# A change to a kernel

A Trainium2 kernel in raw Bass. Each change is traced through the code before it is run; then its result is given, and at the end why.

## The inputs

The reference program's inputs, by name, type and shape:

~~~text
x: float32 [8, 56, 256]
ctx_2048: float32 [8, 1500, 256]
mask_BxS2_ff1: float32 [8, 1500]
L0_xattn_Wq: float32 [256, 2048]
L0_xattn_Wk: float32 [256, 512]
L0_xattn_Wv: float32 [256, 512]
L0_xattn_Wo: float32 [2048, 256]
L0_xattn_q_norm_w: float32 [128]
L0_xattn_k_norm_w: float32 [128]
L0_ffn_gate_w: float32 [256, 8]
L0_ffn_w_gate: float32 [8, 256, 176]
L0_ffn_w_up: float32 [8, 256, 176]
L0_ffn_w_down: float32 [8, 176, 256]
L0_ffn_sw_gate: float32 [256, 352]
L0_ffn_sw_up: float32 [256, 352]
L0_ffn_sw_down: float32 [352, 256]
L1_xattn_Wq: float32 [256, 256]
L1_xattn_bq: float32 [256]
L1_xattn_Wk: float32 [256, 256]
L1_xattn_bk: float32 [256]
L1_xattn_Wv: float32 [256, 256]
L1_xattn_bv: float32 [256]
L1_xattn_Wqf: float32 [64, 16]
L1_xattn_Wkf: float32 [64, 16]
L1_xattn_Wo: float32 [256, 256]
L1_xattn_bo: float32 [256]
L1_ffn_router_weight: float32 [8, 256]
L1_ffn_gate_up_proj: float32 [8, 352, 256]
L1_ffn_down_proj: float32 [8, 256, 176]
L1_ffn_sh_gate_w: float32 [704, 256]
L1_ffn_sh_up_w: float32 [704, 256]
L1_ffn_sh_down_w: float32 [256, 704]
L1_ffn_shared_gate_w: float32 [1, 256]
~~~

## The kernel

This version passes the check below. Parts that the changes do not touch are left out, as marked.

~~~python
from contextlib import ExitStack
import concourse.bass as bass
from concourse import mybir
F32 = mybir.dt.float32
F32R = mybir.dt.float32r
ALU = mybir.AluOpType
ACT = mybir.ActivationFunctionType
AX = mybir.AxisListType.X
B = 8
S = 56
D = 256
DC = D // 128
NTOK = B * S
TT = 4
TP = NTOK // TT
SK = 1500
KC = 3
CH = SK // KC
KT = 12
KP = SK // KT
TPC = KT // KC
NH = 16
HD = 128
# ... lines 24 to 44 left out
def wait(eng, sem, value):
    if isinstance(value, int) and value <= 0:
        return
    eng.wait_ge(sem, value)
# ... lines 49 to 61 left out
    def sb(self, name, shape, dt=F32):
        return self.ctx.enter_context(self.nc.sbuf_tensor(f"{self.name}_{name}", shape, dt))
    def ps(self, name, shape):
        return self.ctx.enter_context(self.nc.psum_tensor(f"{self.name}_{name}", shape, F32))
    def sem(self, name):
        self.sems.append(self.nc.alloc_semaphore(f"{self.name}_{name}"))
        return self.sems[-1]
# ... lines 69 to 72 left out
def layernorm_transposed(nc, name, x, xnT, ident, halves=None):
    with ExitStack() as ctx:
# ... lines 75 to 81 left out
        eps = p.sb("eps", [128, 1])
# ... lines 83 to 89 left out
        def _(dve):
            nc.vector.memset(eps[:], 0.0).then_inc(var_done, 1)
# ... lines 92 to 97 left out
            nc.vector.tensor_scalar(var[:], mv[:, :, 1], LN_EPS, None, ALU.add).then_inc(var_done, 1)
# ... lines 99 to 103 left out
            nc.vector.tensor_scalar(tmp[:], tmp[:], -0.5, 1.5, ALU.mult, ALU.add).then_inc(newton, 1)
# ... lines 105 to 120 left out
        def _(act):
            nc.scalar.preload_act_table_set(LN_EXP)
            act.wait_ge(var_done, 2)
            nc.scalar.activation(rstd[:], var[:], ACT.Ln, bias=eps[0:TP, 0:1]).then_inc(guess_done, 1)
            act.wait_ge(guess_done, 1)
            nc.scalar.activation(rstd[:], rstd[:], ACT.Exp, scale=-0.5, bias=eps[0:TP, 0:1]).then_inc(guess_done, 1)
# ... lines 127 to 139 left out
def sums_and_queries(nc, kv, qT, q0, raw, ct, kk, wk0, wv0, a, ident):
    with ExitStack() as ctx:
# ... lines 142 to 165 left out
        raw_q = p.sb("raw_q", [128, DC, 2 * HD])
        wq = [p.sb(f"wq{i}", [128, DC, 2 * HD], F32R) for i in range(2)]
        raw_a = p.sb("raw_a", [128, DC, G * HD])
        nw = p.sb("nw", [128, 3])
        eps = p.sb("eps", [128, 1])
        mean_mat = p.sb("mean_mat", [128, 128], F32R)
        work = p.sb("work", [128, 2, CH])
        sq = [p.sb(f"sq{i}", [128, 2, NTOK], F32R) for i in range(2)]
# ... lines 174 to 177 left out
        proj = p.ps("proj", [128, 512])
        mean = p.ps("mean", [128, 512])
# ... lines 180 to 195 left out
        proj_done, proj_free, sq_done, sq_hi, sq_lo, mean_done, mean_free, rs_done = (p.sem(s) for s in (
            "proj_done", "proj_free", "sq_done", "sq_hi", "sq_lo", "mean_done", "mean_free", "rs_done"))
        kproj_done, ksq_done, kmean_done, kmean_free, krs_done, k_full, k_hi, k_lo, q0_hi, q0_lo = (
            p.sem(s) for s in ("kproj_done", "ksq_done", "kmean_done", "kmean_free", "krs_done", "k_full", "k_hi",
                               "k_lo", "q0_hi", "q0_lo"))
# ... lines 201 to 228 left out
        def _(sp):
            def load(i, c):
                wait(sp, t_lo, (i - 1) * KC + c + 1)
                src = a["ctxT"][one(context(i)), :, c * CH:(c + 1) * CH]
                sp.dma_start(raw[:, c], src.rearrange("a (k p) n -> p (a k) n", p=128)).then_inc(loaded[c], 16)
            def load_heads(pair):
                wait(sp, q_lo, pair)
                y = bass.ds(pair * 2 * HD, 2 * HD) if not isinstance(pair, int) else \
                    slice(pair * 2 * HD, (pair + 1) * 2 * HD)
# ... lines 238 to 263 left out
        def _(pe):
            def keys(i, c, m):
                wait(pe, t_lo, i * KC + c + 1)
                wait(pe, ks_lo, 4 * (i * KC + c) + 2 * m)
                for k in range(DC):
                    last = mm3(nc, keys_ps[:, 0:CH], wk[0][:, k, m * 128:(m + 1) * 128],
# ... lines 270 to 280 left out
            def features(i, t):
                c, n = divmod(t, TPC)
                y = slice(n * KP, (n + 1) * KP)
                for half in range(2):
                    wait(pe, ks_lo, 4 * (i * KC + c) + 2 * (half + 1))
                    wait(pe, (kp_low, kp_high)[half], i * KT + t)
                    for g in range(2):
                        z = slice(g * D, (g + 1) * D)
                        for w in (1, 0):
                            last = nc.tensor.matmul(feat[0:KP, half, z], ks[:, c, 2 * half + g, y], f2[:, w, :],
                                                    start=(w == 1), stop=(w == 0), skip_group_check=True)
                    last.then_inc(feat_done, 1)
            def add(i, g):
# ... lines 294 to 315 left out
            def turn_x():
                for c, bank in enumerate((proj, mean)):
# ... lines 318 to 323 left out
            def project(h, k, pair):
# ... lines 325 to 327 left out
                y = slice(k * HD, (k + 1) * HD)
                for c in range(DC):
                    last = mm3(nc, proj[:, 0:NTOK], wq[0][:, c, y], wq[1][:, c, y], xnT[0][:, c, :], xnT[1][:, c, :],
                               c == 0, c == DC - 1)
                last.then_inc(proj_done, 1)
            def mean_square(h, k):
                wait(pe, sq_lo, h + 1)
                wait(pe, mean_free, h + 1)
                for half in (1, 0):
                    last = nc.tensor.matmul(mean[:, 0:NTOK], mean_mat[:], sq[half][:, k, :],
                                            start=(half == 1), stop=(half == 0))
                last.then_inc(mean_done, 1)
            def key_project(n):
# ... lines 341 to 344 left out
                c, y = n // 2, slice(n % 2 * HD, (n % 2 + 1) * HD)
                for d in range(DC):
                    last = mm3(nc, (proj, keys_ps)[n % 2][:, 0:CH], wk0[0][:, d, y], wk0[1][:, d, y],
                               ct[0][:, c, d, :], ct[1][:, c, d, :], d == 0, d == DC - 1)
                last.then_inc(kproj_done, 1)
            def key_mean(n):
                pe.wait_ge(ksq_done, n + 1)
                wait(pe, kmean_free, n)
                nc.tensor.matmul(mean[:, 0:CH], mean_mat[:].bitcast(F32), work[:, n % 2, :],
                                 start=True, stop=True).then_inc(kmean_done, 1)
            def step(i, first, last):
                for t in range(KT):
                    values(i, t)
                    features(i, t)
                    if t % GROUP == GROUP - 1:
                        if t >= GROUP:
                            add(i, t // GROUP - 1)
                        elif not first:
                            add(i - 1, NG - 1)
# ... lines 364 to 385 left out
            add(B - 1, NG - 1)
# ... lines 387 to 389 left out
        def _(act):
# ... lines 391 to 394 left out
            def keys(i, c, m):
                wait(act, k_done, 2 * (i * KC + c) + m + 1)
                wait(act, feat_done, 2 * ((i - 1) * KT + TPC * (c + 1)))
                for h in range(2):
                    y = slice(64 * h, 64 * (h + 1))
                    nc.scalar.activation(ks[0:64, c, 2 * m + h, :], keys_ps[y, 0:CH], ACT.Identity,
                                         bias=bk[y, m:m + 1]).then_inc(ks_hi, 1)
# ... lines 402 to 410 left out
            def square(h, k):
                wait(act, proj_done, h + 1)
                nc.scalar.activation(work[:, k, 0:NTOK], proj[:, 0:NTOK], ACT.Square, bias=zero[:, 0:1]).then_inc(sq_done, 1)
            def root(h, k):
                wait(act, mean_done, h + 1)
                nc.scalar.activation(work[:, k, 0:NTOK], mean[:, 0:NTOK], ACT.Ln, bias=eps[:, 0:1]).then_inc(mean_free, 1)
                wait(act, mean_free, h + 2)
                nc.scalar.activation(work[:, k, 0:NTOK], work[:, k, 0:NTOK], ACT.Exp, scale=-0.5, bias=zero[:, 0:1])\
# ... lines 419 to 422 left out
            def key_square(n):
                act.wait_ge(kproj_done, n + 1)
                wait(act, k_lo, n - 1)
                nc.scalar.activation(work[:, n % 2, :], (proj, keys_ps)[n % 2][:, 0:CH], ACT.Square,
                                     bias=zero[:, 0:1]).then_inc(ksq_done, 1)
            def key_root(n):
                act.wait_ge(kmean_done, n + 1)
                nc.scalar.activation(work[:, n % 2, :], mean[:, 0:CH], ACT.Ln, bias=eps[:, 0:1]).then_inc(kmean_free, 1)
                act.wait_ge(kmean_free, n + 1)
                nc.scalar.activation(work[:, n % 2, :], work[:, n % 2, :], ACT.Exp, scale=-0.5, bias=zero[:, 0:1])\
                    .then_inc(krs_done, 1)
            def step(i, first, last):
                for t in range(KT):
# ... lines 436 to 438 left out
                    nc.scalar.activation(kp[:, t % RING, 0:512], feat[0:KP, 0, :], ACT.Relu,
                                         bias=zero[0:KP, 0:1]).then_inc(kp_low, 1)
# ... lines 441 to 476 left out
            nc.scalar.activation(rstd[:], var[:], ACT.Ln, bias=zero[0:TP, 0:1]).then_inc(guess_done, 1)
            act.wait_ge(guess_done, 1)
            nc.scalar.activation(rstd[:], rstd[:], ACT.Exp, scale=-0.5, bias=zero[0:TP, 0:1]).then_inc(guess_done, 1)
# ... lines 480 to 484 left out
            for c in range(DC):
                act.wait_ge(turned_done, c + 1)
                nc.scalar.activation(xnT[0][:, c, :], (proj, mean)[c][:, 0:NTOK], ACT.Copy).then_inc(x_hi, 1)
# ... lines 488 to 493 left out
        def _(dve):
            def keys(i, c, m):
                for h in range(2):
                    y = slice(64 * h, 64 * (h + 1))
                    wait(dve, ks_hi, 4 * (i * KC + c) + 2 * m + h + 1)
                    nc.vector.scalar_tensor_tensor(ks[64:128, c, 2 * m + h, :], keys_ps[y, 0:CH],
                                                   bk[y, m:m + 1], ks[0:64, c, 2 * m + h, :].bitcast(F32),
                                                   ALU.add, ALU.subtract).then_inc(ks_lo, 1)
            def read_blocks(i):
# ... lines 503 to 510 left out
                for n in range(2):
                    r = slice(64 * n, 64 * (n + 1))
                    wait(dve, tmp_done, 2 * i + n + 1)
                    nc.vector.tensor_tensor(to[r, :, 0:HE], tmp[r], src[r, :, 0:HE], ALU.add).then_inc(kv_done, 1)
            def round_square(h, k):
                wait(dve, sq_done, h + 1)
                nc.vector.tensor_copy(sq[0][:, k, :], work[:, k, 0:NTOK]).then_inc(sq_hi, 1)
            def normalise(h, k):
                wait(dve, rs_done, h + 1)
                to = qT[:, one(h), :].rearrange("p a n -> p (a n)")
                nc.vector.scalar_tensor_tensor(to, proj[:, 0:NTOK], nw[:, 2:3], work[:, k, 0:NTOK],
                                               ALU.mult, ALU.mult).then_inc(proj_free, 1)
            def split_first_queries(half):
                dve.wait_ge(proj_free, NH + 1)
                for y in (slice(0, NH // 2), slice(NH // 2, NH)):
                    if half == 0:
# ... lines 527 to 531 left out
            def key_normalise(n):
                dve.wait_ge(krs_done, n + 1)
                nc.vector.tensor_tensor(work[:, n % 2, :], (proj, keys_ps)[n % 2][:, 0:CH], work[:, n % 2, :],
                                        ALU.mult).then_inc(k_full, 1)
                dve.wait_ge(k_full, n + 1)
                nc.vector.tensor_copy(kk[:, n // 2, n % 2, :], work[:, n % 2, :]).then_inc(k_hi, 1)
            def sharpen():
# ... lines 539 to 543 left out
                nc.vector.tensor_scalar(guess[:], guess[:], -0.5, 1.5, ALU.mult, ALU.add).then_inc(newton, 1)
# ... lines 545 to 547 left out
            def step(i, first, last):
                for t in range(KT):
# ... lines 550 to 571 left out
                    if first and t == 5:
                        dve.wait_ge(nw_loaded, 32)
                        nc.vector.scalar_tensor_tensor(nw[:, 2:3], nw[:, 0:1], HD ** -0.5, nw[:, 1:2],
# ... lines 575 to 578 left out
            nc.vector.memset(eps[:], RMS_EPS).then_inc(set0, 1)
            nc.vector.memset(mean_mat[:].bitcast(F32), 1.0 / HD).then_inc(set0, 1)
# ... lines 581 to 593 left out
            nc.vector.tensor_scalar(var[:], mv[:, :, 1], LN_EPS, None, ALU.add).then_inc(var_done, 1)
            dve.wait_ge(w_hi, 2)
            nc.vector.tensor_tensor(wv[1][:], raw_w[:, 1], wv[0][:].bitcast(F32), ALU.subtract).then_inc(w_lo, 1)
            sharpen()
            for t in range(TT):
                nc.vector.tensor_scalar(xn[:, t, :], x[:, t, :], mv[:, t, 0:1], rstd[:, t:t + 1],
                                        ALU.subtract, ALU.mult).then_inc(xn_done, 1)
            dve.wait_ge(f_hi_done, 1)
            nc.vector.tensor_tensor(f2[0:64, 1, :], fmap[0:64, :], f2[0:64, 0, :].bitcast(F32),
                                    ALU.subtract).then_inc(f_split, 1)
            dve.wait_ge(const_loaded, 32)
            dve.wait_ge(set0, 5)
            keys(0, 0, 0)
            for c in range(DC):
                dve.wait_ge(x_hi, c + 1)
                nc.vector.tensor_tensor(xnT[1][:, c, :], (proj, mean)[c][:, 0:NTOK], xnT[0][:, c, :].bitcast(F32),
                                        ALU.subtract).then_inc((proj_free, mean_free)[c], 1)
            keys(0, 0, 1)
            dve.wait_ge(m_loaded, 16)
            run_peeled(dve, step)
            key_normalise(NK - 1)
            read_blocks(B - 1)
            dve.wait_ge(q0_lo, 2)
            dve.wait_ge(kv_done, 4 * B)
            dve.wait_ge(proj_free, NH + 1)
        @block.gpsimd
        def _(pool):
            def split(i, c):
                wait(pool, t_hi, i * KC + c + 1)
                nc.gpsimd.tensor_tensor(ct[1][:, c], raw[:, c], ct[0][:, c].bitcast(F32), ALU.subtract).then_inc(t_lo, 1)
            def split_heads(pair):
                wait(pool, q_hi, pair + 1)
                nc.gpsimd.tensor_tensor(wq[1][:], raw_q[:], wq[0][:].bitcast(F32), ALU.subtract).then_inc(q_lo, 1)
            def split_square(h, k):
                wait(pool, sq_hi, h + 1)
                nc.gpsimd.tensor_tensor(sq[1][:, k, :], work[:, k, 0:NTOK], sq[0][:, k, :].bitcast(F32),
                                        ALU.subtract).then_inc(sq_lo, 1)
            def split_a(w, n):
                pool.wait_ge(a_hi, n + 1)
                nc.gpsimd.tensor_tensor(w[1][:], raw_a[:], w[0][:].bitcast(F32), ALU.subtract).then_inc(a_lo, 1)
            def key_low(n):
                pool.wait_ge(k_hi, n + 1)
                nc.gpsimd.tensor_tensor(kk[:, n // 2, 2 + n % 2, :], work[:, n % 2, :],
                                        kk[:, n // 2, n % 2, :].bitcast(F32), ALU.subtract).then_inc(k_lo, 1)
            def step(i, first, last):
                for t in range(KT):
                    if t % GROUP == 0:
                        wait(pool, sums_done, NG * i + t // GROUP - 1)
                    nc.gpsimd.tensor_tensor(vs[:, t % RING, :, HE:RV],
                                            masks[:, one(context(i) * KT + t), :].to_broadcast([KP, NH, 1]),
                                            zeros[:], ALU.add).then_inc(v_mask, 1)
                    if last and t > FIRST_KEYS_AT:
                        key_low(t - FIRST_KEYS_AT - 1)
                    for k, h in queries_at(i, last, t, SQUARE_AT):
                        split_square(h, k)
                    for which in split_at(i, last, t):
                        split(*which)
                    if first and t == 1:
                        split_heads(0)
                    if not last and t == KT - 1:
                        split_heads(i + 1)
                    if first and t == 3:
                        split_a(wk0, 0)
                    if first and t == 10:
                        split_a(wv0, 1)
            nc.gpsimd.memset(fmap[:], 0.0).then_inc(fmap_set, 1)
            identity(nc, pool, ident[:], 128, ident_zero, ident_done)
            nc.gpsimd.memset(zeros[:], 0.0).then_inc(zeros_set, 1)
            pool.wait_ge(zeros_set, 1)
            pool.wait_ge(t_hi, 1)
            nc.gpsimd.tensor_tensor(ct[1][:, 0, 1, :], raw[:, 0, 1, :], ct[0][:, 0, 1, :].bitcast(F32),
                                    ALU.subtract).then_inc(t_lo, 1)
            split(0, 1)
            pool.wait_ge(m_loaded, 16)
            run_peeled(pool, step)
            key_low(NK - 1)
            pool.wait_ge(a_lo, 2)
            pool.wait_ge(k_lo, NK)
def softmax_attention(nc, qT, rz, ctx_dram, ctxT_dram, wk, wv, raw_t, ct, kk, q, ident):
    with ExitStack() as ctx:
        p = Phase(nc, ctx, "att")
# ... lines 675 to 681 stand in the diff
        nmx = p.sb("nmx", [TP, 4])
        z = p.sb("z", [TP, NJ, KC])
        zsum = p.sb("zsum", [TP, NJ])
        pT = [p.sb(f"pT{i}", [KP, 3, QU], F32R) for i in range(2)]
        cs = [p.sb(f"cs{i}", [128, DC, QU], F32R) for i in range(2)]
        eps = p.sb("eps", [128, 2])
        proj = p.ps("proj", [128, 2, 512])
        mean = p.ps("mean", [128, 512])
        ring = p.ps("ring", [128, 3, 512])
        csum = p.ps("csum", [128, 2, 512])
        eps_set = p.sem("eps_set")
# ... lines 693 to 698 stand in the diff
        ring_full, ring_free = p.sem("ring_full"), p.sem("ring_free")
        nmx_done, exp_done, rz_done = (p.sem(s) for s in ("nmx_done", "exp_done", "rz_done"))
        pT_hi, pv_done, cs_hi, cs_lo = (p.sem(s) for s in ("pT_hi", "pv_done", "cs_hi", "cs_lo"))
        out_full, out_free, zsum_done = p.sem("out_full"), p.sem("out_free"), p.sem("zsum_done")
        block = ctx.enter_context(nc.Block())
        NE = 3 + KC
        NS = 2 * KC
        NSC = 4 * KC
        NR = NSC + KT
        PIECES = DC * KC
        FIRST_ROWS = ((), range(0, 3), range(3, 6), range(6, KT))
        SEQ = [(0, 0), (0, 1), (1, 0), (1, 1), (0, 2), (0, 3), (1, 2), (1, 3), (0, 4), (0, 5), (1, 4), (1, 5)]
        SPLIT_AT = {2: 0, 4: 1, 5: 2, 8: 3, 9: 4, 11: 5}
        @block.sync
        def _(sp):
            def load_t(b):
                wait(sp, t_lo, (b - 1) * PIECES)
                for c in range(KC):
                    y = slice(c * CH, (c + 1) * CH)
                    src = ctxT_dram[bass.ds(b, 1), :, y] if not isinstance(b, int) else ctxT_dram[b:b + 1, :, y]
                    sp.dma_start(raw_t[:, c], src.rearrange("a (k p) n -> p (a k) n", p=128)).then_inc(t_loaded[c], 16)
            def load_n(b):
                for half in range(2):
                    wait(sp, n_lo, (b - 1) * KT + (half + 1) * (KT // 2))
                    rows = slice(half * (SK // 2), (half + 1) * (SK // 2))
                    src = ctx_dram[bass.ds(b, 1), rows, :] if not isinstance(b, int) else ctx_dram[b:b + 1, rows, :]
                    sp.dma_start(raw_n[:, half], src.rearrange("a (j p) c -> p (a j) c", p=KP))\
                        .then_inc(n_loaded[half], 16)
            load_n(0)
            load_t(1)
            load_n(1)
            with sp.Fori(2, B) as b:
                load_t(b)
                load_n(b)
        @block.tensor
        def _(pe):
            def key_step(b, u, part, i):
                n = (2 * b + u - 1) * NS + i
                c, g = i // 2, 2 * u + i % 2
                if part == 0:
                    if u == 0 and i % 2 == 0:
                        wait(pe, t_lo, (b - 1) * PIECES + DC * (c + 1))
                    wait(pe, k_full, n - 1)
                    for d in range(DC):
                        last = mm3(nc, proj[:, i % 2, 0:CH], wk[0][:, d, g * HD:(g + 1) * HD],
                                   wk[1][:, d, g * HD:(g + 1) * HD], ct[0][:, c, d, :], ct[1][:, c, d, :], d == 0, d == DC - 1)
                    last.then_inc(proj_done, 1)
                else:
                    wait(pe, sq_lo, n + 1)
# ... lines 748 to 757 stand in the diff
                wait(pe, out_free, 2 * b + u)
                for gi in range(2):
                    w = slice((2 * u + gi) * HD, (2 * u + gi + 1) * HD)
                    x = slice(gi * QG, (gi + 1) * QG)
                    for i in range(DC):
                        last = mm3(nc, mean[:, x], wv[0][:, i, w], wv[1][:, i, w],
                                   cs[0][:, i, x], cs[1][:, i, x], i == 0, i == DC - 1)
                last.then_inc(out_full, 1)
            def scores(b, u):
                for j in range(4):
                    gi = j // 2
                    for c in range(KC):
                        r = (2 * b + u) * NR + j * KC + c
                        if j % 2 == 0:
                            wait(pe, k_lo, (2 * b + u - 1) * NS + 2 * c + gi + 1)
                        if u == 0 and j == 0 and c == 0:
                            wait(pe, q_lo, 2 * b)
                        wait(pe, ring_free, r - 2)
                        h = 8 * u + 2 * j
                        mm3(nc, ring[0:TP, c, 0:CH], q[0][:, h:h + 2, :], q[1][:, h:h + 2, :],
                            kk[:, c, gi, :], kk[:, c, 2 + gi, :],
                            True, True).then_inc(ring_full, 1)
            def unit(b, u, keys, before):
                def turn(t):
                    if t % TPC == 0:
                        wait(pe, exp_done, (2 * b + u) * NE + 3 + t // TPC + 1)
                    wait(pe, ring_free, (2 * b + u) * NR + NSC + t - 2)
                    for j in range(4):
                        last = nc.tensor.transpose(ring[0:KP, t % 3, j * TP:(j + 1) * TP],
                                                   pr[:, j, t * KP:(t + 1) * KP], ident[0:TP, 0:TP])
                    last.then_inc(ring_full, 1)
                if keys:
                    key_step(*keys, *SEQ[0])
                    key_step(*keys, *SEQ[1])
                turn(0)
                turn(1)
                if before:
                    output(*before)
                for t in range(KT):
                    if t + 2 < KT:
                        turn(t + 2)
                    wait(pe, ring_free, (2 * b + u) * NR + NSC + t + 1)
                    if u == 0:
                        wait(pe, n_lo, b * KT + t + 1)
                    if t == 0:
                        wait(pe, cs_lo, (2 * b + u) * DC)
                    for i in range(DC):
                        last = mm3(nc, csum[:, i, 0:QU], cn[0][:, t, i * 128:(i + 1) * 128],
                                   cn[1][:, t, i * 128:(i + 1) * 128], pT[0][:, t % 3, :], pT[1][:, t % 3, :],
                                   t == 0, t == KT - 1)
                    last.then_inc(pv_done, 1)
                    if keys and t + 2 < len(SEQ):
                        key_step(*keys, *SEQ[t + 2])
            def batch(b, first, last):
                scores(b, 0)
                unit(b, 0, (b, 1), None if first else (b - 1, 1))
                scores(b, 1)
                unit(b, 1, None if last else (b + 1, 0), (b, 0))
            pe.wait_ge(eps_set, 4)
            batch(0, True, False)
            with pe.Fori(1, B - 1) as b:
                batch(b, False, False)
            batch(B - 1, False, True)
            output(B - 1, 1, 0)
        @block.scalar
        def _(act):
            def split_t(b, n):
                c, d = n // DC, n % DC
                wait(act, t_loaded[c], 16 * b)
                wait(act, proj_done, (2 * b - 2) * NS + 2 * (c + 1))
                nc.scalar.activation(ct[0][:, c, d, :], raw_t[:, c, d, :], ACT.Copy).then_inc(t_hi, 1)
            def key_step(b, u, part, i):
                n = (2 * b + u - 1) * NS + i
# ... lines 831 to 838 stand in the diff
                    wait(act, ln_done, n + 1)
                    nc.scalar.activation(work[:, i % 2, :], work[:, i % 2, :], ACT.Exp, scale=-0.5,
                                         bias=eps[:, 1:2]).then_inc(rs_done, 1)
            def exponential(u, j, c, keys):
                nc.scalar.activation(pr[:, j, keys], pr[:, j, keys], ACT.Exp, scale=-1.0, bias=nmx[:, j:j + 1],
                                     accum_out=z[:, 4 * u + j, c:c + 1]).then_inc(exp_done, 1)
            def exponentials(b, u):
                for j in range(4):
                    wait(act, nmx_done, b * NJ + 4 * u + j + 1)
                    if u == 0 and j == 0:
                        wait(act, rz_done, b)
                    exponential(u, j, 0, slice(0, CH if j == 3 else SK))
            def unit(b, u, keys, pieces):
                if keys:
                    key_step(*keys, *SEQ[0])
                for t in range(KT):
                    wait(act, ring_full, (2 * b + u) * NR + NSC + t + 1)
                    wait(act, pv_done, (2 * b + u) * KT + t - 2)
                    nc.scalar.activation(pT[0][:, t % 3, :], ring[0:KP, t % 3, 0:QU], ACT.Copy).then_inc(pT_hi, 1)
                    if t + 1 < KC:
                        exponential(u, 3, t + 1, slice((t + 1) * CH, (t + 2) * CH))
                    if keys and t >= 1:
                        key_step(*keys, *SEQ[t])
                    if pieces is not None and t in SPLIT_AT:
                        split_t(pieces, SPLIT_AT[t])
                wait(act, pv_done, (2 * b + u + 1) * KT)
                wait(act, out_full, 2 * b + u)
                for i in range(DC):
                    nc.scalar.activation(cs[0][:, i, :], csum[:, i, 0:QU], ACT.Copy).then_inc(cs_hi, 1)
            def batch(b, last):
                exponentials(b, 0)
                unit(b, 0, (b, 1), None if last else b + 1)
                exponentials(b, 1)
                unit(b, 1, None if last else (b + 1, 0), None)
            nc.scalar.preload_act_table_set(LN_EXP)
            act.wait_ge(eps_set, 4)
            batch(0, False)
            with act.Fori(1, B - 1) as b:
                batch(b, False)
            batch(B - 1, True)
        @block.vector
        def _(dve):
            def split_t(b, n):
                wait(dve, t_hi, (b - 1) * PIECES + n + 1)
                x = (slice(None), n // DC, n % DC)
                nc.vector.tensor_tensor(ct[1][x], raw_t[x], ct[0][x].bitcast(F32), ALU.subtract).then_inc(t_lo, 1)
            def split_n(b, t):
                half, j = divmod(t, KT // 2)
                wait(dve, n_loaded[half], 16 * (b + 1))
                wait(dve, pv_done, (2 * b - 1) * KT + t + 1)
                nc.vector.tensor_copy(cn[0][:, t, :], raw_n[:, half, j, :]).then_inc(n_hi, 1)
            def split_q(b, half):
                wait(dve, ring_full, (2 * b - 1) * NR + NSC)
                for y in (slice(0, NH // 2), slice(NH // 2, NH)):
                    src = qT[:, y, bass.ds(b * S, S)] if not isinstance(b, int) else qT[:, y, b * S:(b + 1) * S]
                    if half == 0:
                        nc.vector.tensor_scalar(q[0][:, y], src, 1.0, None, ALU.mult).then_inc(q_hi, 1)
                    else:
                        wait(dve, q_hi, 2 * b)
                        nc.vector.tensor_tensor(q[1][:, y], src, q[0][:, y].bitcast(F32), ALU.subtract).then_inc(q_lo, 1)
            def key_step(b, u, part, i):
                n = (2 * b + u - 1) * NS + i
                c, gi = i // 2, i % 2
# ... lines 902 to 908 stand in the diff
                                            ALU.mult).then_inc(k_full, 1)
                    wait(dve, k_full, n + 1)
                    if i == 0:
                        wait(dve, ring_full, (2 * b + u - 1) * NR + NSC)
                    nc.vector.tensor_copy(kk[:, c, gi, :], work[:, i % 2, :]).then_inc(k_hi, 1)
            def split_sums(b, u):
                for i in range(DC):
                    wait(dve, cs_hi, (2 * b + u) * DC + i + 1)
                    nc.vector.tensor_tensor(cs[1][:, i, :], csum[:, i, 0:QU], cs[0][:, i, :].bitcast(F32),
                                            ALU.subtract).then_inc(cs_lo, 1)
            def output(b, u):
                wait(dve, out_full, 2 * b + u + 1)
                x = bass.ds(b * S, S) if not isinstance(b, int) else slice(b * S, (b + 1) * S)
                nc.vector.tensor_scalar(qT[:, 8 * u:8 * u + 8, x],
                                        mean[:, 0:QU].rearrange("p (h t) -> p h t", t=S), 1.0, None,
                                        ALU.mult).then_inc(out_free, 1)
            def scores(b, u, before):
                for j in range(4):
                    for c in range(KC):
                        wait(dve, ring_full, (2 * b + u) * NR + j * KC + c + 1)
                        if j == 0 and c == 0:
                            wait(dve, ring_full, (2 * b + u) * NR)
                        if c == 0:
                            wait(dve, exp_done, (2 * b + u - 1) * NE + (j + 1 if j < 3 else NE))
                        nc.vector.tensor_scalar(pr[:, j, c * CH:(c + 1) * CH], ring[0:TP, c, 0:CH], -1.0, 3.0e38,
                                                ALU.mult, ALU.min, accum_out=mn[:, j, c:c + 1]).then_inc(ring_free, 1)
                    wait(dve, ring_free, (2 * b + u) * NR + (j + 1) * KC)
                    nc.vector.tensor_reduce(nmx[:, j:j + 1], mn[:, j, :], AX, ALU.min).then_inc(nmx_done, 1)
                    if u == 0 and not before:
                        for t in FIRST_ROWS[j]:
                            split_n(b, t)
                if before:
                    split_sums(*before)
            def unit(b, u, keys, pieces, before):
                if keys:
                    key_step(*keys, *SEQ[0])
                for t in range(KT):
                    wait(dve, pT_hi, (2 * b + u) * KT + t + 1)
                    nc.vector.tensor_tensor(pT[1][:, t % 3, :], ring[0:KP, t % 3, 0:QU],
                                            pT[0][:, t % 3, :].bitcast(F32), ALU.subtract).then_inc(ring_free, 1)
                    if t == 0 and before:
                        output(*before)
                    if keys and t >= 1:
                        key_step(*keys, *SEQ[t])
                    if pieces is not None and t in SPLIT_AT:
                        split_t(pieces, SPLIT_AT[t])
                    if u == 1 and keys and t in (2, 6):
                        split_q(keys[0], (2, 6).index(t))
                    if u == 1 and keys and t >= 3:
                        split_n(keys[0], t - 3)
                    if u == 1 and t == 2:
                        wait(dve, exp_done, (2 * b + 2) * NE)
                        nc.vector.tensor_reduce(zsum[:], z[:], AX, ALU.add).then_inc(zsum_done, 1)
                        wait(dve, zsum_done, b + 1)
                        x = bass.ds(b * NJ, NJ) if not isinstance(b, int) else slice(b * NJ, (b + 1) * NJ)
                        nc.vector.reciprocal(rz[:, x], zsum[:]).then_inc(rz_done, 1)
                if u == 1 and keys:
                    for t in range(KT - 3, KT):
                        split_n(keys[0], t)
            def batch(b, first, last):
                before = None if first else (b - 1, 1)
                scores(b, 0, before)
                unit(b, 0, (b, 1), None if last else b + 1, before)
                scores(b, 1, (b, 0))
                unit(b, 1, None if last else (b + 1, 0), None, (b, 0))
            nc.vector.memset(eps[:, 0:1], RMS_EPS).then_inc(eps_set, 1)
            nc.vector.memset(eps[:, 1:2], 0.0).then_inc(eps_set, 1)
            nc.vector.memset(mean_mat[:].bitcast(F32), 1.0 / HD).then_inc(eps_set, 1)
            nc.vector.memset(z[:], 0.0).then_inc(eps_set, 1)
            batch(0, True, False)
            with dve.Fori(1, B - 1) as b:
                batch(b, False, False)
            batch(B - 1, False, True)
            split_sums(B - 1, 1)
            output(B - 1, 1)
            dve.wait_ge(out_free, 2 * B)
            dve.wait_ge(rz_done, B)
        @block.gpsimd
        def _(pool):
            def key_step(b, u, part, i):
# ... lines 989 to 999 stand in the diff
            def split_n(b, t):
                half, j = divmod(t, KT // 2)
                wait(pool, n_hi, b * KT + t + 1)
                nc.gpsimd.tensor_tensor(cn[1][:, t, :], raw_n[:, half, j, :], cn[0][:, t, :].bitcast(F32),
                                        ALU.subtract).then_inc(n_lo, 1)
            def batch(b, last):
                for part, i in SEQ:
                    key_step(b, 1, part, i)
                if not last:
                    for s, (part, i) in enumerate(SEQ):
                        key_step(b + 1, 0, part, i)
                        for t in N_AFTER.get(s, ()):
                            split_n(b + 1, t)
            for t in range(KT):
                split_n(0, t)
            batch(0, False)
            with pool.Fori(1, B - 1) as b:
                batch(b, False)
            batch(B - 1, True)
def attention_output(nc, x, x_dram, oT, rz, wo_dram, ident, before, following):
    with ExitStack() as ctx:
        p = Phase(nc, ctx, "wo")
        raw = p.sb("raw", [128, NH, D])
        wo = [p.sb(f"wo{i}", [128, NH, D], F32R) for i in range(2)]
        ones_mat = p.sb("ones_mat", [TP, 128], F32R)
        rz_r = p.sb("rz_r", [TP, B * NJ], F32R)
        rz2 = [p.sb(f"rz{i}", [TP, B * NJ]) for i in range(2)]
        diag = [p.sb(f"diag{i}", [TP, 2, NJ, TP], F32R) for i in range(2)]
        o = [p.sb(f"o{i}", [128, 2, NH, TP], F32R) for i in range(2)]
        spread = p.ps("spread", [128, 2, 2, 512])
        out = p.ps("out", [128, 2, 512])
        ones_set, rz_hi, rz_lo, diag_hi, diag_lo, spread_done, scaled, o_hi, o_lo = (p.sem(s) for s in (
            "ones_set", "rz_hi", "rz_lo", "diag_hi", "diag_lo", "spread_done", "scaled", "o_hi", "o_lo"))
        w_hi, w_lo, out_done, added, x_loaded = (p.sem(s) for s in ("w_hi", "w_lo", "out_done", "added", "x_loaded"))
        order_set = p.sem("order_set")
        loaded = [p.sem(f"loaded{i}") for i in range(4)]
        block = ctx.enter_context(nc.Block())
        QUARTER = NH // 4
        def heads(i):
            return slice(i * QUARTER, (i + 1) * QUARTER)
        def tokens(b):
            return slice(b % 2 * S, (b % 2 + 1) * S)
        def diagonal(engine, b, half):
            return engine.tensor_tensor(diag[half][:, b % 2], ident[0:TP, None, 0:TP].to_broadcast([TP, NJ, TP]),
                                        rz2[half][:, b * NJ:(b + 1) * NJ].unsqueeze(2).to_broadcast([TP, NJ, TP]),
                                        ALU.mult)
        @block.sync
        def _(sp):
            for i in range(4):
                y = slice(i * QUARTER * HD, (i + 1) * QUARTER * HD)
                sp.dma_start(raw[:, heads(i), :], wo_dram[y, :].rearrange("(h p) n -> p h n", p=128))\
                    .then_inc(loaded[i], 16)
            sp.dma_start(x[:], x_dram.rearrange("(t p) d -> p t d", p=TP)).then_inc(x_loaded, 16)
            following.load(sp)
        @block.vector
        def _(dve):
            nc.vector.memset(ones_mat[:].bitcast(F32), 1.0).then_inc(ones_set, 1)
            nc.vector.tensor_copy(rz_r[:], rz[:]).then_inc(rz_hi, 1)
            dve.wait_ge(rz_hi, 1)
            nc.vector.tensor_copy(rz2[0][:], rz_r[:].bitcast(F32)).then_inc(rz_hi, 1)
            nc.vector.tensor_tensor(rz2[1][:], rz[:], rz_r[:].bitcast(F32), ALU.subtract).then_inc(rz_lo, 1)
            dve.wait_ge(rz_hi, 2)
            def scale(b):
                for i in range(2):
                    dve.wait_ge(spread_done, b + 1)
                    y = oT[:, 8 * i:8 * i + 8, b * S:(b + 1) * S]
                    nc.vector.tensor_tensor(y, y, spread[:, b % 2, i, 0:QU].rearrange("p (h t) -> p h t", t=S),
                                            ALU.mult).then_inc(scaled, 1)
            def split(b):
                dve.wait_ge(o_hi, b + 1)
                nc.vector.tensor_tensor(o[1][:, b // 2 % 2, :, tokens(b)], oT[:, :, b * S:(b + 1) * S],
                                        o[0][:, b // 2 % 2, :, tokens(b)].bitcast(F32), ALU.subtract).then_inc(o_lo, 1)
            def add(t):
                if t == 0:
                    dve.wait_ge(x_loaded, 16)
                dve.wait_ge(out_done, t + 1)
                nc.vector.tensor_tensor(x[:, t, :], x[:, t, :], out[0:TP, t % 2, 0:D], ALU.add).then_inc(added, 1)
            def set_diagonal(b):
                wait(dve, spread_done, b - 1)
                diagonal(nc.vector, b, 0).then_inc(diag_hi, 1)
            set_diagonal(0)
            set_diagonal(1)
            for b in range(B):
# ... lines 1083 to 1090 left out
                if b == 6:
                    add(0)
            for t in range(1, TT):
                add(t)
# ... lines 1095 to 1121 left out
        def _(pe):
            pe.wait_ge(ones_set, 1)
            def spread_out(b):
# ... lines 1125 to 1127 left out
                for i in range(2):
                    for half in (1, 0):
                        last = nc.tensor.matmul(spread[:, b % 2, i, 0:QU], ones_mat[:],
                                                diag[half][:, b % 2, 4 * i:4 * i + 4, :],
                                                start=(half == 1), stop=(half == 0))
# ... lines 1133 to 1186 left out
def mixture(nc, name, x, xnT, xn, weights, before, ident, normalise, shared_gate=False):
    with ExitStack() as ctx:
# ... lines 1189 to 1201 left out
        same = p.sb("same", [TP, TT, E, E])
# ... lines 1203 to 1223 left out
        def _(pe):
# ... lines 1225 to 1230 left out
            def widen(n):
                pe.wait_ge(w_lo, NW * n + 2)
                wait(pe, hid_done, n - 1)
                for i, out in enumerate((gate, up)):
                    for c in range(DC):
                        w = [half[:, n % 3, i, c, 0:size(n)] for half in wide]
# ... lines 1237 to 1270 left out
        def _(act):
# ... lines 1272 to 1282 left out
            nc.scalar.activation(prob[:], prob[:], ACT.Exp, bias=zero[0:TP, 0:1]).then_inc(act_r, 1)
            if shared_gate:
                nc.scalar.activation(share[:], logit[:, :, E], ACT.Exp, scale=-1.0, bias=zero[0:TP, 0:1]).then_inc(act_r, 1)
# ... lines 1286 to 1290 left out
            for n in range(blocks + LAG):
                if n < blocks:
                    act.wait_ge(gates_done, n + 1)
                    wait(act, hid_done, n - 1)
                    nc.scalar.activation(silu[0:size(n), n % 2, :], gate[0:size(n), n % 2, 0:NTOK], ACT.Silu,
                                         bias=zero[0:size(n), 0:1]).then_inc(silu_done, 1)
# ... lines 1297 to 1320 left out
        def _(dve):
# ... lines 1322 to 1333 left out
            then(nc.vector.tensor_reduce(tot[:], prob[:], AX, ALU.add))
# ... lines 1335 to 1342 left out
            then(nc.vector.tensor_tensor(rank[:], rank[:], same[:], ALU.add))
            then(nc.vector.tensor_reduce(place[:], rank[:], AX, ALU.add))
            then(nc.vector.tensor_scalar(place[:], place[:], 1.5, None, ALU.is_lt))
            then(nc.vector.tensor_tensor(comb[:, :, 0:E], place[:], prob[:], ALU.mult))
            if normalise:
                then(nc.vector.tensor_reduce(tot[:], comb[:, :, 0:E], AX, ALU.add))
# ... lines 1349 to 1351 left out
            if shared_gate:
                dve.wait_ge(act_r, 2)
                then(nc.vector.tensor_scalar(share[:], share[:], 1.0, None, ALU.add))
# ... lines 1355 to 1379 left out
            for t in range(TT):
                nc.vector.tensor_tensor(x[:, t, :], x[:, t, :], down[0:TP, t // 2, (t % 2) * D:(t % 2 + 1) * D],
                                        ALU.add).then_inc(added, 1)
            dve.wait_ge(added, TT)
def linear_readout(nc, x, xnT, kv, wq_dram, bq_dram, wf_dram, wo_dram, bo_dram, ident, following):
    with ExitStack() as ctx:
# ... lines 1386 to 1469 left out
        def _(act):
            act.wait_ge(set0, 2)
            act.wait_ge(loaded, 32)
            for m in range(DC):
                act.wait_ge(q_done, m + 1)
                nc.scalar.activation(qT[:, m, :], q_ps[:, m, 0:NTOK], ACT.Identity, bias=bq[:, m:m + 1]).then_inc(qT_done, 1)
            for j in range(NH // 2):
                act.wait_ge(qf_ps, j + 1)
                nc.scalar.activation(qf[:, j, :], q_ps[:, j % 2, 0:NTOK], ACT.Relu, bias=zero[:, 0:1]).then_inc(qf_done, 1)
        @block.vector
        def _(dve):
            def divide(b):
                dve.wait_ge(read_done, b + 1)
                o = out_ps[0:S, b % 2, 0:NH * RV].rearrange("p (h n) -> p h n", n=RV)
                nc.vector.tensor_scalar(den[:, b, :], o[:, :, HE], 1e-8, None, ALU.add).then_inc(den_done, 1)
# ... lines 1485 to 1495 left out
            for t in range(TT):
                dve.wait_ge(y_done, t + 1)
                nc.vector.tensor_tensor(x[:, t, :], x[:, t, :], out_ps[0:TP, t % 2, 0:D], ALU.add).then_inc(added, 1)
                dve.wait_ge(added, 2 * t + 1)
                nc.vector.tensor_tensor(x[:, t, :], x[:, t, :], bo[:], ALU.add).then_inc(added, 1)
            dve.wait_ge(added, 2 * TT)
def build(nc, a, out):
    with ExitStack() as ctx:
# ... lines 1504 to 1509 left out
        with ExitStack() as attention:
            h = Phase(nc, attention, "attention")
            wk = [h.sb(f"wk{i}", [128, DC, G * HD], F32R) for i in range(2)]
            wv = [h.sb(f"wv{i}", [128, DC, G * HD], F32R) for i in range(2)]
            ct = [h.sb(f"ct{i}", [128, KC, DC, CH], F32R) for i in range(2)]
            raw_t = h.sb("raw_t", [128, KC, DC, CH])
            kk = h.sb("kk", [128, KC, 4, CH], F32R)
# ... lines 1517 to 1521 left out
        before = p.sb("before", [128, E, E])
# ... lines 1523 to 1539 left out
def kernel(**inputs):
# ... lines 1541 to 1548 left out
    arrays = {
# ... lines 1550 to 1554 left out
        "qnorm": g["L0_xattn_q_norm_w"].reshape(HD, 1), "knorm": g["L0_xattn_k_norm_w"].reshape(HD, 1),
# ... lines 1556 to 1578 left out
~~~

## The check

Each version is built for the chip and then run in the instruction-level simulator with its race detector on. The run must end, and the outputs must be finite and agree with the reference within bounds. A version can fail by a data race, a semaphore race, a deadlock, NaN or inf, wrong values, a read of memory that it has not written, or a refusal by the build. The simulator fills memory that was never written with NaN and refuses most reads of bytes that still belong to an earlier tile. The race detector takes semaphore waits and drains, with what follows from them, as order. Queue order serves between TensorE's matmuls and transposes, except in the row-tile case below; on another engine it does not order a compute instruction's write after an earlier compute instruction's read, whatever the distance. It also counts as data races, when nothing orders them, two engines on one PSUM bank and 32-partition quadrant, reads included; two matmuls from different row tiles of one tiling mode into one bank and quadrant; and two Pool instructions in which different Q7 cores both read or both write the same 16 partitions, the cores being counted from each operand's start partition. A wait on an engine's compute instruction covers its earlier compute instructions. Most reads of SBUF or PSUM bytes last written under another tensor's name are refused, padding included.

## Change 1, to the kernel above

~~~diff
--- before.py
+++ after.py
@@ -675,7 +675,9 @@
         raw_n = p.sb("raw_n", [KP, 2, KT // 2, D])
         cn = [p.sb(f"cn{i}", [KP, KT, D], F32R) for i in range(2)]
         work = p.sb("work", [128, 2, CH])
-        sq = [p.sb(f"sq{i}", [128, 2, CH], F32R) for i in range(2)]
+        high = p.sb("high", [HD // 2, 2, CH])
+        folded = p.sb("folded", [HD // 2, CH])
+        sq = p.sb("sq", [128, 2, CH], F32R)
         mean_mat = p.sb("mean_mat", [128, 128], F32R)
         pr = p.sb("pr", [TP, 4, SK])
         mn = p.sb("mn", [TP, 4, KC])
@@ -693,6 +695,7 @@
         t_loaded = [p.sem(f"t_loaded{c}") for c in range(KC)]
         n_loaded = [p.sem(f"n_loaded{i}") for i in range(2)]
         t_hi, t_lo, n_hi, n_lo, q_hi, q_lo = (p.sem(s) for s in ("t_hi", "t_lo", "n_hi", "n_lo", "q_hi", "q_lo"))
+        folds = p.sem("folds")
         proj_done, sq_done, sq_hi, sq_lo, mean_done, ln_done, rs_done = (p.sem(s) for s in (
             "proj_done", "sq_done", "sq_hi", "sq_lo", "mean_done", "ln_done", "rs_done"))
         k_full, k_hi, k_lo = (p.sem(s) for s in ("k_full", "k_hi", "k_lo"))
@@ -748,10 +751,8 @@
                     wait(pe, ln_done, n)
                     if i == 0:
                         wait(pe, out_free, 2 * b + u - 1)
-                    for half in (1, 0):
-                        last = nc.tensor.matmul(mean[:, 0:CH], mean_mat[:], sq[half][:, i % 2, :],
-                                                start=(half == 1), stop=(half == 0))
-                    last.then_inc(mean_done, 1)
+                    nc.tensor.matmul(mean[:, 0:CH], mean_mat[:], sq[:, i % 2, :], start=True, stop=True)\
+                        .then_inc(mean_done, 1)
             def output(b, u, ahead=NS):
                 wait(pe, cs_lo, (2 * b + u + 1) * DC)
                 wait(pe, ln_done, (2 * b + u) * NS + ahead)
@@ -831,8 +832,11 @@
                 if part == 0:
                     wait(act, proj_done, n + 1)
                     wait(act, k_lo, n - 1)
-                    nc.scalar.activation(work[:, i % 2, :], proj[:, i % 2, 0:CH], ACT.Square,
-                                         bias=eps[:, 1:2]).then_inc(sq_done, 1)
+                    wait(act, sq_lo, n - 1)
+                    nc.scalar.activation(work[0:HD // 2, i % 2, :], proj[0:HD // 2, i % 2, 0:CH], ACT.Square,
+                                         bias=eps[0:HD // 2, 1:2])
+                    nc.scalar.activation(high[:, i % 2, :], proj[HD // 2:HD, i % 2, 0:CH], ACT.Square,
+                                         bias=eps[0:HD // 2, 1:2]).then_inc(sq_done, 1)
                 else:
                     wait(act, mean_done, n + 1)
                     nc.scalar.activation(work[:, i % 2, :], mean[:, 0:CH], ACT.Ln, bias=eps[:, 0:1]).then_inc(ln_done, 1)
@@ -902,7 +906,8 @@
                 if part == 0:
                     wait(dve, sq_done, n + 1)
                     wait(dve, mean_done, n - 1)
-                    nc.vector.tensor_copy(sq[0][:, i % 2, :], work[:, i % 2, :]).then_inc(sq_hi, 1)
+                    nc.vector.tensor_tensor(sq[0:HD // 2, i % 2, :], work[0:HD // 2, i % 2, :], high[:, i % 2, :],
+                                            ALU.add).then_inc(sq_hi, 1)
                 else:
                     wait(dve, rs_done, n + 1)
                     nc.vector.tensor_tensor(work[:, i % 2, :], proj[:, i % 2, 0:CH], work[:, i % 2, :],
@@ -989,11 +994,18 @@
                 n = (2 * b + u - 1) * NS + i
                 c, gi = i // 2, i % 2
                 if part == 0:
+                    wait(pool, sq_done, n + 1)
+                    wait(pool, sq_lo, n)
+                    wait(pool, k_lo, n - 1)
+                    nc.gpsimd.tensor_tensor(folded[:], work[0:HD // 2, i % 2, :], high[:, i % 2, :], ALU.add)\
+                        .then_inc(folds, 1)
                     wait(pool, sq_hi, n + 1)
-                    nc.gpsimd.tensor_tensor(sq[1][:, i % 2, :], work[:, i % 2, :], sq[0][:, i % 2, :].bitcast(F32),
+                    wait(pool, folds, n + 1)
+                    nc.gpsimd.tensor_tensor(sq[HD // 2:HD, i % 2, :], folded[:], sq[0:HD // 2, i % 2, :].bitcast(F32),
                                             ALU.subtract).then_inc(sq_lo, 1)
                 else:
                     wait(pool, k_hi, n + 1)
+                    wait(pool, sq_lo, n + 1)
                     nc.gpsimd.tensor_tensor(kk[:, c, 2 + gi, :], work[:, i % 2, :], kk[:, c, gi, :].bitcast(F32),
                                             ALU.subtract).then_inc(k_lo, 1)
             N_AFTER = {11: range(KT)}
~~~

### Trace

1. Hunks in order.
- 675: `sq` pair becomes one F32R tile `[128, 2, CH]`; new fp32 `high` `[64, 2, 500]` and `folded` `[64, 500]`.
- 693: new semaphore `folds`.
- 748: two mean matmuls become one with `start=True, stop=True` on `sq[:, i % 2, :]`, still incrementing `mean_done`.
- 831: ACT gains `wait(act, sq_lo, n - 1)`; Square splits into `proj[0:64]` to `work[0:64]` and `proj[64:128]` to `high`.
- 902: DVE writes `sq[0:64] = work[0:64] + high`, increments `sq_hi`.
- 989: Pool adds `folded = work[0:64] + high`, then `sq[64:128] = folded - sq[0:64]`; new waits on `sq_done`, `sq_lo`, `k_lo`, `folds`.

2. Index n. `n = (2b + u - 1) * 6 + i`, and `SEQ` as (part, i) gives the order P0(0), P0(1), P1(0), P1(1), P0(2), P0(3), P1(2), P1(3), P0(4), P0(5), P1(4), P1(5) on every engine. The first call (b=0, u=1) has n = 0..5, (1,0) has 6..11, the last (7,1) has 84..89. Slot i % 2 equals n % 2. Each counter rises once per n, `folds` included, so `folds >= n + 1` means fold n is complete.

3. Arithmetic. With s the squares, `sq[p]` holds the rounded s[p] + s[p+64] and `sq[64+p]` holds the rounding residual. `mean_mat` is 1/128 everywhere, so the matmul sums 128 partitions to (sum of all 128 squares)/128, the same quantity as before. The DVE sum and the Pool sum are the same fp32 add before rounding, so the residual is as small as the old low half. Values are preserved. All 128 partitions of `sq` are written under that name before `wait(pe, sq_lo, n + 1)`, which follows `sq_hi` through Pool's wait.

4. Space. Old `sq`: 2 × 4000 = 8000 bytes per partition. New: 4000 + 4000 + 2000 = 10000 bytes. Growth is 2000 bytes; the total cannot be formed because several allocations are left out.

5. Legality. The second Square reads PSUM partitions 64..127 and writes SBUF 0..63; `keys` in the first phase has this form (`ks[0:64, ...]` from `keys_ps[y]`, h = 1). Its bias is an SBUF pointer at partition 0, aligned with the output. The DVE add has both SBUF inputs at partition 0, so the cross-quadrant hang described in the Trainium skill (VectorE: DVE Perf Modes) is not set up. The Pool subtract has both inputs at partition 0, all operands in SBUF, and its output at partition 64. Whether the builder accepts a shifted Pool output is something the Trainium skill does not say; the check's wording, cores "counted from each operand's start partition", provides for operands with different starts.

6. ACT writes of `work[0:64]` and `high`, slot n % 2. Previous readers of `high`: DVE add and Pool fold of n−2. `sq_lo >= n − 1` means Pool subtract n−2 finished, which waited `sq_hi >= n − 1` and `folds >= n − 1`. For n = 2: `sq_lo >= 1` covers both readers of n = 0. `work` readers: Pool P1(n−2), closed by `k_lo >= n − 1`, which followed `k_hi`. The first Square has no increment, but `sq_done` on the second covers the earlier one.

7. Ln(n) overwrites `work[:, n % 2]`, which the fold reads. `mean_done >= n + 1` follows the matmul, `sq_lo >= n + 1`, and `folds >= n + 1`. Ordered. DVE's write of `sq[0:64]` waits `mean_done >= n − 1`, covering matmul n−2 and Pool's read before it. Pool's write of `sq[64:128]` waits `sq_hi >= n + 1`, which inherits the same order.

8. `folded` reuse. Fold n waits `sq_lo >= n`, so subtract n−1 has finished reading; subtract n waits `folds >= n + 1`. For n = 89: `sq_lo >= 89`, then `folds >= 90`. Single buffering is sound.

9. Pool core mapping. The Trainium skill (GPSIMD Engine Reference) states that consecutive Pool instructions are not a barrier between Q7 cores. Counting from each operand's start, the subtract S(n) writes partitions 64..127 with cores 0..3, while the 128-partition low-key instruction L(n) writes `kk` partitions 64..127 with cores 4..7. That is different cores writing the same 16 partitions, so every S and L pair needs order. Folds F read and write 0..63 with cores 0..3, as do the reads of S and L there, and `split_n` starts all operands at partition 0: no conflict among these.

10. Pool stream: F0 S0 F1 S1 L0 L1 F2 S2 F3 S3 L2 L3 F4 ...
- S0 before L0: `sq_lo >= 1`. Closed.
- S1 before L0: L0 waits only `sq_lo >= 1` and `k_hi >= 1`. Does `k_hi >= 1` imply S1 is complete? DVE order is add0, add1, mul0, copy0; mul0 waits `rs_done >= 1`; Exp0 follows Ln0, which waits `mean_done >= 1`; matmul 0 waits `sq_lo >= 1`. ACT's earlier waits in P0(1) are `proj_done >= 2` and zero-valued ones. `sq_lo >= 2` first enters at PE's P1(1), after mean 0.
- Interleaved waits may carry it. PE issues P0(0), P0(1), turn 0, turn 1, turn 2, pv 0, then SEQ[2] (mean 0), turn 3, pv 1, SEQ[3] (mean 1, `sq_lo >= 2`), turn 4. ACT at t = 2 waits `ring_full` for turn 2 only, then runs SEQ[2]. DVE at t = 2 waits `pT_hi` for t = 2, then SEQ[2], giving `k_hi`. Turn 2 precedes PE's `sq_lo >= 2` wait, so nothing in this chain carries S1's completion.
- So L0 is issued directly after S1 with no wait covering S1.

11. Middle and last trips. For the pair (2,3): F2 waits `k_lo >= 1` (L0 done); S2 against L1: F2 does not wait `k_lo >= 2`, and S2's `sq_hi >= 3` follows ACT's `k_lo >= 1` only, and `folds >= 3`. A wait on a Pool instruction covers its earlier ones, so `folds >= 3` (F2) covers L1. Closed. S3 against L2: L2 waits `sq_lo >= 3`, S2 only; `k_hi >= 3` comes at t = 6, chained to turn 6 and mean 2, while `sq_lo >= 4` is waited at SEQ[7], after turn 7 is issued. Open again. Every even n repeats this, up to S89 against L88. For odd n, `sq_lo >= n + 1` is exact.

12. `split_n` after L(5) writes `cn[1]` partitions 0..124, cores 4..7 on 64..124. L5's wait `sq_lo >= 6` precedes it, covering S5. The next F waits order it before later S through `folds`.

13. Deadlock check. Each new wait names an earlier entry of the same order or an earlier step of its own entry (`sq_done >= n + 1`, `folds >= n + 1`): F2's `k_lo >= 1` refers to L0, already issued; ACT's `sq_lo >= n − 1` refers to an earlier pair. No cycle forms.

14. Weighing. Values, initialisation and liveness hold. The unordered pair S(n+1), L(n) for even n has cores 0..3 and cores 4..7 both writing partitions 64..127, first at S1 and L0, on every schedule since no wait links them. A build refusal of the shifted Pool output or of space is possible but not shown by printed lines. The forecast is a data race reported between S1 and L0.

Verdict before the run: it fails with a data race (chance of passing: 22 in 100).

### Result

The version failed with a data race.

~~~text
RaceCondition: Serialization hazard (Pool instruction with Q7 core 0 writing SBUF partitions 64-79 then Pool instruction with Q7 core 4 writing SBUF partitions 64-79): the earlier instruction is Pool instruction #177 and engine Pool is only synchronized with Pool instructions through #176 when the current instruction issues; two Q7 cores both reading, or both writing, the same 16 SBUF partitions at the same time can corrupt data and hang the Pool engine (seen on trn2 hardware). Make the Pool engine wait for the earlier instruction's completion before it issues the current one.
Earlier instruction:
I-6912 :  PL TensorTensor wait:S[att_folds]>=2 out=[dt.float32r@att_sq_set+64500:[[1000, 64], [1, 500]]] in=[dt.float32@att_folded_set:[[500, 64], [1, 500]], dt.float32@att_sq_set+500:[[1000, 64], [1, 500]]] op=AluOpType.subtract  update:S[att_sq_lo]++1
Current instruction:
I-6915 :  PL TensorTensor wait:S[att_sq_lo]>=1 out=[dt.float32r@attention_kk_set+1000:[[6000, 128], [1, 500]]] in=[dt.float32@att_work_set:[[1000, 128], [1, 500]], dt.float32@attention_kk_set:[[6000, 128], [1, 500]]] op=AluOpType.subtract  update:S[att_k_lo]++1
~~~

## Trying a fix

Steps 10 and 11 found it: #177 (I-6912, `att_folds` >= 2) is S1, cores 0..3 writing `sq` partitions 64..127; I-6915 is L0, whose `att_sq_lo` >= 1 covers only S0. The low-key wait must count both subtracts of its pair.

~~~diff
--- before.py
+++ after.py
@@ -1006,5 +1006,5 @@
                 else:
                     wait(pool, k_hi, n + 1)
-                    wait(pool, sq_lo, n + 1)
+                    wait(pool, sq_lo, n + 2 - i % 2)
                     nc.gpsimd.tensor_tensor(kk[:, c, 2 + gi, :], work[:, i % 2, :], kk[:, c, gi, :].bitcast(F32),
                                             ALU.subtract).then_inc(k_lo, 1)
~~~

For even n the low-key subtract now waits for both subtracts of its pair, S1 before L0 and S89 (`sq_lo >= 90`) before L88; odd n keeps its exact count. Both subtracts stand earlier in the Pool queue and S(n+1) needs no `k_lo` from L(n), so no deadlock arises. Fold waits cover the opposite order. No space is added. What remains is a fault behind the first, in accuracy or a left-out line; a pass is likely. Chance of passing: 88 in 100.

The patched version passed the check.

The run confirms that the patched version passes the check; it was not run on a chip. The patch cures the fault: for even `n` the low-key write waits for both subtracts of its pair, and for odd `n` the count is unchanged. It gives up only the overlap of that write with the pair's second subtract. The fold and the single mean matmul stay.

## Why change 1 failed

The check's rule, taken from its message, decides: two Q7 cores must not both read, or both write, the same 16 partitions unordered, even of different tensors; here both write. Before the change both Pool writes started at partition 0, so each group of 16 had one core. Queue order between Pool instructions is no barrier between the cores. On a chip, the message reports corruption and hangs on trn2; whether the cores meet depends on timing.

The trace in hindsight. Steps 9 and 10 decided it: they named the pair in the message and showed that `k_hi >= 1` does not carry `sq_lo >= 2`.

Step 12 is false in its numbers: "`split_n` after L(5)" and "L5's wait `sq_lo >= 6`". `N_AFTER` applies in the loop over `key_step(b + 1, 0, ...)`, so `split_n(1, t)` follows n = 11, whose wait is `sq_lo >= 12`. The conclusion holds.

Step 4 left the space open because of left-out allocations, and step 5 rested partly on analogy with `keys`. The build accepted the space and the shifted Pool output. The repeats of step 11 are the same fault, closed in the patched version.

To carry over. When a Pool instruction gets an operand with a new start partition, list the Pool instructions that can run beside it in issue order and check that a wait or a drain, directly or through a chain, orders any two in which different cores both read, or both write, the same 16 partitions, even of different tensors. In a paired schedule, compute the wait value for even and odd indices separately.
